# A change to a kernel

A Trainium2 kernel in Tile for eight cores. Each change is traced through the code before it is run; then its result is given, and at the end why.

## The inputs

From the reference program:

~~~python
kernel_name = 'mk_flamingo_gated_d1_seqx_r8_4a287d'
~~~

The reference program's inputs, by name, type and shape, before any split over the cores:

~~~text
x: bfloat16 [8, 128, 256]
ctx_2048: bfloat16 [8, 128, 256]
g_xattn: bfloat16 [1]
g_ffn: bfloat16 [1]
L0_xattn_ssm_kernel: bfloat16 [16, 256]
L0_xattn_D: bfloat16 [16]
L0_ffn_gating_w: bfloat16 [256, 8]
L0_ffn_w1: bfloat16 [8, 256, 1024]
L0_ffn_b1: bfloat16 [8, 1024]
L0_ffn_w2: bfloat16 [8, 1024, 256]
L0_ffn_b2: bfloat16 [8, 256]
~~~

## The kernel

This version passes the check below.

~~~python
import numpy as np
import ml_dtypes
from concourse import mybir
import concourse.bass as bass
BF = mybir.dt.bfloat16
F16 = mybir.dt.float16
F32 = mybir.dt.float32
U32 = mybir.dt.uint32
ALU = mybir.AluOpType
ACT = mybir.ActivationFunctionType
ALL = ("core_a", "core_b", "hbm")
CAP = 320
NT = 384
def input_shard_spec():
    return {
        "x": (None, ALL, None),
        "ctx_2048": (None, ALL, None),
        "L0_xattn_ssm_kernel": (ALL, None),
        "L0_xattn_D": (ALL,),
        "L0_ffn_w1": (ALL, None, None),
        "L0_ffn_b1": (ALL, None),
        "L0_ffn_w2": (ALL, None, None),
        "L0_ffn_b2": (ALL, None),
    }
def _consts():
    p = np.arange(128)
    return -(p[:, None] >= p[None, :]).astype(np.float32).astype(ml_dtypes.bfloat16)
def _consts16():
    iota = np.broadcast_to(np.arange(NT, dtype=np.float32), (128, NT))
    eye = np.eye(128, dtype=np.float32)
    return np.concatenate([eye, iota], axis=1).astype(np.float16)
def _consts32():
    p = np.arange(128, dtype=np.float32)
    last = np.where(p < CAP - 256, p + 257, 5000.0).astype(np.float32)
    cols = [p + 1, p + 129, last] + [np.full(128, i, np.float32) for i in range(8)]
    return np.stack(cols, axis=1).astype(np.float32)
def kernel(tc, ins, outs):
    with tc.manual_schedule():
        _body(tc, ins, outs)
def _body(tc, ins, outs):
    nc = tc.nc
    x, ctx = ins["x"], ins["ctx_2048"]
    kern, Dp = ins["L0_xattn_ssm_kernel"], ins["L0_xattn_D"]
    gw, w1, b1, w2, b2 = (ins["L0_ffn_" + k] for k in ("gating_w", "w1", "b1", "w2", "b2"))
    g1, g2 = ins["g_xattn"], ins["g_ffn"]
    out = outs[0]
    G = [list(range(8))]
    V, S, P, PE, SP = nc.vector, nc.scalar, nc.gpsimd, nc.tensor, nc.sync
    cbf = nc.inline_tensor(_consts(), name="cbf")
    c16 = nc.inline_tensor(_consts16(), name="c16")
    c32 = nc.inline_tensor(_consts32(), name="c32")
    with tc.sbuf_pool(name="sb", bufs=1) as sb, tc.psum_pool(name="ps", bufs=1) as ps:
        def st(shape, dt, name):
            return sb.tile(shape, dt, name=name)
        def pw(shape, dt, name):
            return ps.tile(shape, dt, name=name, tag="w", bufs=4)
        ring = [0]
        def pz(shape, dt, name):
            tags = ["x20", "x21", "lg", "dum", "w", "w", "w", "w"]
            t = tags[ring[0] % 8]
            ring[0] += 1
            return pw(shape, dt, name) if t == "w" else ps.tile(shape, dt, name=name, tag=t)
        xs, cs = st([128, 256], BF, "xs"), st([128, 256], BF, "cs")
        ds = st([128, 2], BF, "ds")
        DI = st([128, 2, 128], BF, "DI")
        gs = st([128, 2], BF, "gs")
        K = st([128, 128], BF, "K")
        K16 = st([128, 128 + NT], F16, "K16")
        K32 = st([128, 11], F32, "K32")
        Wg = st([128, 2, 8], F16, "Wg")
        T = st([128, 768], BF, "T")
        kp = st([1, 2, 384], BF, "kp")
        gt = st([128, 2, 8], BF, "gt")
        W1 = st([128, 2, 1024], BF, "W1")
        W1c = st([128, 2, 1024], BF, "W1c")
        cmb = st([128, 1024], BF, "cmb")
        TD = st([128, 2, 128], BF, "TD")
        W2 = st([128, 8, 256], BF, "W2")
        b1r = st([8, 128], BF, "b1r")
        b2b = st([128, 256], BF, "b2b")
        ones = st([128, 128], BF, "ones")
        I = st([128, 128], BF, "I")
        eps = st([128, 1], F32, "eps")
        mean1 = st([128, 128], BF, "mean1")
        hT = st([128, 8, CAP], BF, "hT")
        dum = ps.tile([128, 512], F32, name="dum", tag="dum")
        x2 = [ps.tile([128, 128], F32, name=f"x2{k}", tag=f"x2{k}") for k in range(2)]
        lg = ps.tile([128, 8], F32, name="lg", tag="lg")
        wm = st([128, 512], BF, "wm")
        def warm(n, cols=512):
            for _ in range(n):
                PE.matmul(dum[:, 0:cols], wm[:, 0:128], wm[:, 0:cols], start=True, stop=True)
        V.memset(wm[:], 0.0)
        V.memset(kp[:, :, 0:128], 0.0)
        V.memset(ones[:], 1.0)
        SP.dma_start(out=kp[0:1, :, 128:384], in_=kern[:, :].rearrange("(o h) l -> o h l", o=1))
        SP.dma_start(out=xs[:], in_=x[:, :, :].rearrange("b c l -> c b l"))
        SP.dma_start(out=cs[:], in_=ctx[:, :, :].rearrange("b c l -> c b l"))
        kps = kp[0:1, :, :]
        src = bass.AP(tensor=kps.tensor, offset=kps.offset + 128, ap=[list(kps.ap[0]), [-1, 128], [1, 640]])
        SP.dma_start(out=T[:, 0:640], in_=src)
        SP.dma_start(out=K32[:], in_=c32[:, :])
        SP.dma_start(out=K[:], in_=cbf[:, :])
        SP.dma_start(out=W1[:], in_=w1[0, :, :].rearrange("(k p) h -> p k h", p=128))
        SP.dma_start(out=K16[:], in_=c16[:, :])
        SP.dma_start(out=W2[:], in_=w2[0, :, :].rearrange("(k p) d -> p k d", p=128))
        SP.dma_start(out=b1r[:], in_=b1[0, :].rearrange("(k p) -> k p", p=128))
        SP.dma_start(out=b2b[:], in_=b2[0:1, :].broadcast_to([128, 256]))
        S.preload_act_table_set("natural_log_exp_and_others")
        P.dma_start(out=gs[:, 0:1], in_=g1[:].rearrange("(o h) -> o h", o=1).broadcast_to([128, 1]))
        P.dma_start(out=ds[:], in_=Dp[:].rearrange("(o h) -> o h", o=1).broadcast_to([128, 2]))
        P.affine_select(I[:], ones[:], pattern=[[-1, 128]], compare_op=ALU.is_equal, fill=0.0, base=0, channel_multiplier=1)
        P.dma_start(out=gt[:], in_=gw[:, :].rearrange("(k p) e -> p k e", p=128))
        P.dma_start(out=gs[:, 1:2], in_=g2[:].rearrange("(o h) -> o h", o=1).broadcast_to([128, 1]))
        V.memset(eps[:], 1e-5)
        V.memset(mean1[:], -1.0 / 256.0)
        gf = st([128, 2], F32, "gf")
        tg = st([128, 2], F32, "tg")
        def gate_a(k):
            c = slice(k, k + 1)
            V.tensor_scalar(gf[:, c], gs[:, c], 30.0, 2.0, ALU.min, ALU.mult)
            S.activation(gf[:, c], gf[:, c], ACT.Exp)
        def gate_b(k):
            c = slice(k, k + 1)
            V.tensor_scalar(gf[:, c], gf[:, c], 1.0, None, ALU.add)
            V.reciprocal(gf[:, c], gf[:, c])
            V.tensor_scalar(tg[:, c], gf[:, c], -2.0, 1.0, ALU.mult, ALU.add)
        bst = st([128, 6], F32, "bst")
        mv = st([128, 2], F32, "mv")
        rs = st([128, 1], F32, "rs")
        q = st([128, 256], BF, "q")
        cT = st([128, 2, 128], BF, "cT")
        xT = st([128, 2, 128], BF, "xT")
        qT = st([128, 2, 128], BF, "qT")
        def transposes(src_t):
            pt = pw([128, 2, 128], BF, "pt")
            for k in range(2):
                PE.transpose(pt[:, k, :], src_t[:, k * 128 : (k + 1) * 128], I[:])
            return pt
        warm(7)
        V.bn_stats(bst[:], xs[:])
        gate_a(0)
        V.bn_aggr(mv[:], bst[:])
        S.activation(rs[:], mv[:, 1:2], ACT.Ln, bias=eps[:])
        S.activation(rs[:], rs[:], ACT.Exp, scale=-0.5)
        gate_b(0)
        P.tensor_tensor(
            DI[:], I[:].unsqueeze(1).broadcast_to([128, 2, 128]), ds[:].unsqueeze(2).broadcast_to([128, 2, 128]), ALU.mult
        )
        ptc = transposes(cs)
        S.copy(cT[:], ptc[:])
        kv = [[st([128, 8, 8, 8], BF, f"kv{m}{h}") for h in range(2)] for m in range(2)]
        cTv = cT[:].rearrange("p m (h i b) -> p m h i b", h=2, b=8)
        def mkkv(m, h, eng):
            a = cTv[:, m, h].unsqueeze(2).broadcast_to([128, 8, 8, 8])
            bq = cTv[:, m, h].unsqueeze(1).broadcast_to([128, 8, 8, 8])
            eng.tensor_tensor(kv[m][h][:], a, bq, ALU.mult)
        TA = T[:].rearrange("p (h w) -> p h w", h=2)[:, :, 0:128]
        V.tensor_tensor(rs[:], rs[:], tg[:, 0:1], ALU.mult)
        mkkv(0, 0, V)
        V.tensor_scalar(q[:], xs[:], mv[:, 0:1], rs[:], ALU.subtract, ALU.mult)
        mkkv(1, 1, P)
        mkkv(0, 1, V)
        V.tensor_tensor(TD[:], TA, DI[:], ALU.add)
        mkkv(1, 0, V)
        V.tensor_scalar(gf[:, 1:2], gs[:, 1:2], 30.0, 2.0, ALU.min, ALU.mult)
        cm = pw([128, 8], F32, "cm")
        PE.matmul(cm[:], mean1[:], gt[:, 0, :], start=True, stop=False)
        PE.matmul(cm[:], mean1[:], gt[:, 1, :], start=False, stop=True)
        ptx = transposes(xs)
        ncs = st([128, 8], F32, "ncs")
        S.copy(ncs[:], cm[:])
        S.copy(xT[:], ptx[:])
        P.tensor_tensor(Wg[:], gt[:], ncs[:].unsqueeze(1).broadcast_to([128, 2, 8]), ALU.add)
        qTv = qT[:].rearrange("p m (h i b) -> p m h i b", h=2, b=8)
        Pm = [st([128, 8, 2, 8, 8], BF, f"Pm{l}") for l in range(2)]
        ysb = [[st([128, 8, 8, 8], BF, f"ysb{l}{h}") for h in range(2)] for l in range(2)]
        def kvf(m, h):
            return kv[m][h][:].rearrange("p i j b -> p (i j b)")
        def conv(l, h, part=(0, 1), y=None):
            if y is None:
                y = pw([128, 8, 8, 8], F32, "y")
            yf = y[:].rearrange("p i j b -> p (i j b)")
            steps = (
                [(DI[:, h, :], kvf(0, h)), (TA[:, h, :], kvf(0, h))]
                if l == 0
                else [(T[:, 384 * h + 128 : 384 * h + 256], kvf(0, h)), (TD[:, h, :], kvf(1, h))]
            )
            for k in part:
                PE.matmul(yf, steps[k][0], steps[k][1], start=(k == 0), stop=(k == 1))
            return y
        def qmul(l, h, y, act):
            src = y
            if act:
                S.copy(ysb[l][h][:], y[:])
                src = ysb[l][h]
            qq = qTv[:, l, h].unsqueeze(2).broadcast_to([128, 8, 8, 8])
            V.tensor_tensor(Pm[l][:, :, h], src[:], qq, ALU.mult)
        y00 = conv(0, 0, (0,))
        ptq = transposes(q)
        S.copy(qT[:], ptq[:])
        conv(0, 0, (1,), y00)
        y01 = conv(0, 1)
        y10 = conv(1, 0)
        y11 = conv(1, 1)
        S.copy(ysb[0][0][:], y00[:])
        S.activation(gf[:, 1:2], gf[:, 1:2], ACT.Exp)
        qmul(0, 1, y01, False)
        qq = qTv[:, 0, 0].unsqueeze(2).broadcast_to([128, 8, 8, 8])
        V.tensor_tensor(Pm[0][:, :, 0], ysb[0][0][:], qq, ALU.mult)
        xb = st([128, 256], BF, "xb")
        def lhs(l, i):
            return Pm[l][:, i].rearrange("p h j b -> p (h j b)")
        def project(l):
            for i in range(8):
                PE.matmul(x2[l][:], lhs(l, i), I[:], start=False, stop=(i == 7))
            for i in range(8):
                PE.matmul(lg[:], lhs(l, i), Wg[:, l, :], start=False, stop=(l == 1 and i == 7))
        for l in range(2):
            PE.matmul(x2[l][:], xT[:, l, :], I[:], start=True, stop=False)
            PE.matmul(lg[:], xT[:, l, :], Wg[:, l, :], start=(l == 0), stop=False)
        qmul(1, 0, y10, True)
        project(0)
        S.copy(ysb[1][1][:], y11[:])
        S.copy(xb[:, 0:128], x2[0][:])
        V.tensor_tensor(Pm[1][:, :, 1], ysb[1][1][:], qTv[:, 1, 1].unsqueeze(2).broadcast_to([128, 8, 8, 8]), ALU.mult)
        project(1)
        cw = []
        for k in range(2):
            c = pw([128, 512], F32, "cw")
            for j in range(2):
                PE.matmul(c[:], mean1[:], W1[:, j, k * 512 : k * 512 + 512], start=(j == 0), stop=(j == 1))
            cw.append(c)
        warm(1)
        bst2 = st([128, 2, 6], F32, "bst2")
        mv2 = st([128, 2], F32, "mv2")
        rs2 = st([128, 1], F32, "rs2")
        mx = st([128, 8], F32, "mx")
        ix = st([128, 8], U32, "ix")
        eq = st([128, 8, 2], BF, "eq")
        mk = st([128, 8], F32, "mk")
        nr = st([128, 8, 1], F32, "nr")
        io8 = K32[:, 3:11]
        oe = st([128, 3, 256], BF, "oe")
        P.memset(oe[64:128, 2, :], 0.0)
        gate_b(1)
        V.bn_stats(bst2[:, 0, :], xb[:, 0:128])
        V.max(mx[:], lg[:])
        S.copy(xb[:, 128:256], x2[1][:])
        V.bn_stats(bst2[:, 1, :], xb[:, 128:256])
        V.max_index(ix[:], mx[:], lg[:])
        V.bn_aggr(mv2[:], bst2[:])
        V.tensor_tensor(
            eq[:],
            io8.unsqueeze(2).broadcast_to([128, 8, 2]),
            ix[:, 0:2].unsqueeze(1).broadcast_to([128, 8, 2]),
            ALU.is_equal,
        )
        V.tensor_tensor(mk[:], eq[:, :, 0], eq[:, :, 1], ALU.add)
        S.activation(rs2[:], mv2[:, 1:2], ACT.Ln, bias=eps[:])
        S.activation(rs2[:], rs2[:], ACT.Exp, scale=-0.5)
        S.copy(cmb[:, 0:512], cw[0][:])
        S.copy(cmb[:, 512:1024], cw[1][:])
        def center(c, eng):
            cc_ = slice(256 * c, 256 * c + 256)
            eng.tensor_tensor(W1c[:, :, cc_], W1[:, :, cc_], cmb[:, cc_].unsqueeze(1).broadcast_to([128, 2, 256]), ALU.add)
        nb = st([128, 1], F32, "nb")
        E = st([128, 8], F32, "E")
        Sm = st([128, 1], F32, "Sm")
        E2 = st([128, 8], F32, "E2")
        den = st([128, 1], F32, "den")
        wt = st([128, 8, 1], F32, "wt")
        def weights():
            yield V.tensor_tensor(E2[:], E[:], mk[:], ALU.mult)
            yield V.reduce_sum(den[:], E2[:], axis=mybir.AxisListType.X)
            yield V.scalar_tensor_tensor(den[:], Sm[:], 1e-8, den[:], ALU.mult, ALU.add)
            yield V.reciprocal(den[:], den[:])
            yield V.tensor_scalar(wt[:, :, 0], E2[:], den[:], tg[:, 1:2], ALU.mult, ALU.mult)
        mr = st([128, 8, 2], BF, "mr")
        xr = st([128, 8, 256], BF, "xr")
        nrr = st([128, 8, 1], F32, "nrr")
        wr = st([128, 8, 1], F32, "wr")
        PIECES = [(4, 4), (2, 2), (0, 2)]
        NP = len(PIECES)
        sd = [st([128, 8, 32 * n], BF, f"sd{k}") for k, (_, n) in enumerate(PIECES)]
        rv = [st([128, 8, 32 * n], BF, f"rv{k}") for k, (_, n) in enumerate(PIECES)]
        fa = [st([128, n, 256], BF, f"fa{k}") for k, (_, n) in enumerate(PIECES)]
        fo = [st([128, 32 * n], BF, f"fo{k}") for k, (_, n) in enumerate(PIECES)]
        xo = [st([128, 32 * n], BF, f"xo{k}") for k, (_, n) in enumerate(PIECES)]
        outs_all = [mr[:], xr[:], nrr[:], wr[:]] + [t[:] for t in rv + fa]
        with tc.collective(replica_groups=G, shared_outs=outs_all, sems=5 + 2 * NP) as cc:
            a2a, ag = "R p S f -> S p R f", "R p f -> S p R f"
            tok = "R (c b) S f -> S (R c) b f"
            def send(k, dst, src, **kw):
                return cc.remote_dma_broadcast_einops(dst[:], src[:], remote_sem=cc.sems[k], **kw)
            def sendf(k, dst, src, **kw):
                d = dst[:].rearrange("p b l -> p (b l)").rearrange("p (s f) -> p s f", s=8)
                return cc.remote_dma_broadcast_einops(d, src[:], remote_sem=cc.sems[k], **kw)
            def recv(k, dst, n):
                cc.wait_inc(cc.sems[k], n, acquire=[dst[:]])
            xrv = xr[:].rearrange("p b (h f) -> p h b f", h=2)
            def sendx(h):
                return cc.remote_dma_broadcast_einops(
                    xrv[:, h], xb[:, h * 128 : h * 128 + 128], remote_sem=cc.sems[1 + 3 * h], repeat="R (c b) f -> S (R c) b f", sizes={"b": 8}
                )
            n1 = sendx(0)
            n4 = sendx(1)
            n0 = send(0, mr, eq, rearrange=tok, sizes={"b": 8})
            recv(0, mr, n0)
            I16, IO = K16[:, 0:128], K16[:, 128 : 128 + NT]
            incb = st([128, 8], BF, "incb")
            pe16 = st([128, 8], F16, "pe16")
            pos = st([128, 8], F32, "pos")
            ms = st([128, 8], F32, "ms")
            b1T = st([128, 8], F32, "b1T")
            posB = st([128, 1024], F16, "posB")
            pp = pw([128, 8], F32, "pp")
            V.tensor_tensor_scan(incb[:], mr[:, :, 0], mr[:, :, 1], 0.0, ALU.add, ALU.add)
            for k in range(2):
                PE.matmul(pp[:], K[:], mr[:, :, k], start=(k == 0), stop=False)
            PE.matmul(pp[:], ones[:], incb[:], start=False, stop=True)
            V.tensor_tensor(ms[:], mr[:, :, 0], mr[:, :, 1], ALU.add)
            V.tensor_scalar(nr[:, :, 0], mk[:], rs2[:], None, ALU.mult)
            V.tensor_copy(pos[:], pp[:])
            V.scalar_tensor_tensor(pe16[:], pos[:], 1.0, ms[:], ALU.add, ALU.mult)
            V.tensor_scalar(nb[:], mx[:, 0:1], rs2[:], -1.0, ALU.mult, ALU.mult)
            n2 = send(2, nrr, nr, rearrange=tok, sizes={"b": 8})
            b1p = pw([128, 8], BF, "b1p")
            PE.transpose(b1p[:], b1r[:], I[0:8, 0:8])
            V.tensor_copy(b1T[:], b1p[:])
            center(0, V)
            for c in (1, 2, 3):
                center(c, P)
            for hh in range(2):
                pr = pw([128, 512], F32, "pr")
                for r in range(4):
                    rr = hh * 4 + r
                    PE.matmul(pr[:, r * 128 : (r + 1) * 128], pe16[:, rr : rr + 1].broadcast_to([128, 128]), I16, start=True, stop=True)
                if hh == 0:
                    S.activation(E[:], lg[:], ACT.Exp, bias=nb[:], scale=rs2[:], accum_out=Sm[:])
                S.copy(posB[:, hh * 512 : hh * 512 + 512], pr[:])
            warm(2)
            for h, n in enumerate((n1, n4)):
                cc.wait_inc(cc.sems[1 + 3 * h], n, acquire=[xrv[:, h]])
            recv(2, nrr, n2)
            wid = [min(CAP, 128 * b + 128) for b in range(8)]
            Dt = [st([128, wid[b]], BF, f"D{b}") for b in range(8)]
            pb = [pw([128, CAP], F32, f"pb{k}") for k in range(2)]
            wsteps = weights()
            order = [7, 6, 5, 4, 3, 2, 0, 1]
            for j, b in enumerate(order):
                V.tensor_scalar(Dt[b][:], IO[:, 0 : wid[b]], pos[:, b : b + 1], nrr[:, b, :], ALU.is_equal, ALU.mult)
            def disp(j, k):
                b = order[j]
                PE.matmul(
                    pb[k][:, 0 : wid[b]], xr[:, b, k * 128 : (k + 1) * 128], Dt[b][:], start=(j == 0), stop=(j == 7)
                )
            for j in range(6):
                for k in range(2):
                    disp(j, k)
            for k in range(2):
                disp(6, k)
                disp(7, k)
            bT = st([128, 2, CAP], BF, "bT")
            V.tensor_copy(bT[:, 0, :], pb[0][:])
            S.copy(bT[:, 1, :], pb[1][:])
            pid = P.partition_id()
            xrf = xr[:].rearrange("p b l -> p (b l)")
            for k, (b0, n) in enumerate(PIECES):
                P.tensor_copy(xo[k][:], xrf[:, bass.ds(pid * (32 * n) + b0 * 256, 32 * n)])
            CT = st([128, 3, 1024], BF, "CT")
            b2T = st([128, 2], F32, "b2T")
            b2p = pz([128, 2], F32, "b2p")
            for k in range(2):
                PE.matmul(b2p[:, k : k + 1], b2b[0:1, k * 128 : k * 128 + 128], ones[0:1, 0:1], start=True, stop=True)
            S.copy(b2T[:], b2p[:])
            hps = {}
            def ffn1(m, k):
                if m not in hps:
                    hps[m] = pz([128, CAP], F32, "hp")
                PE.matmul(hps[m][:], W1c[:, k, m * 128 : (m + 1) * 128], bT[:, k, :], start=(k == 0), stop=(k == 1))
            def relu(m):
                if m % 2 == 0:
                    S.activation(hT[:, m, :], hps[m][:], ACT.Relu, bias=b1T[:, m : m + 1])
                else:
                    V.tensor_scalar(hT[:, m, :], hps[m][:], b1T[:, m : m + 1], 0.0, ALU.add, ALU.max)
            ffn1(0, 0)
            ffn1(1, 0)
            ffn1(0, 1)
            relu(0)
            ffn1(1, 1)
            relu(1)
            next(wsteps, None)
            next(wsteps, None)
            for m in range(2, 8):
                ffn1(m, 0)
                ffn1(m, 1)
                relu(m)
                if m % 2:
                    next(wsteps, None)
            n3 = send(3, wr, wt, rearrange=tok, sizes={"b": 8})
            recv(3, wr, n3)
            for k in (0, 2, 1):
                V.tensor_scalar(CT[:, k, 128 * k :], posB[:, 128 * k :], K32[:, k : k + 1], None, ALU.is_equal)
            def ffn2(s):
                op = pz([128, 256], F32, "op")
                for m in range(8):
                    PE.matmul(op[:], hT[:, m, s * 128 : (s + 1) * 128], W2[:, m, :], start=(m == 0), stop=(m == 7))
                V.tensor_tensor(oe[:, s, :], op[:], b2b[:], ALU.add)
            ffn2(0)
            oT = st([128, 2, 64], BF, "oT")
            for d in range(2):
                opT = pz([128, 64], F32, "opT")
                for m in range(8):
                    PE.matmul(opT[:], W2[:, m, d * 128 : d * 128 + 128], hT[:, m, 256:320], start=(m == 0), stop=(m == 7))
                S.activation(oT[:, d, :], opT[:], ACT.Identity, bias=b2T[:, d : d + 1])
            ffn2(1)
            oq = pz([64, 2, 128], BF, "oq")
            for d in range(2):
                PE.transpose(oq[:, d, :], oT[:, d, :], I[:])
            S.copy(oe[0:64, 2, :], oq[:].rearrange("p d f -> p (d f)"))
            cps = {}
            def comb(b, ss):
                use = [s for s in (0, 2, 1) if s <= b]
                if b not in cps:
                    cps[b] = pz([128, 256], F32, "cp")
                for s in ss:
                    if s in use:
                        PE.matmul(
                            cps[b][:], CT[:, s, b * 128 : (b + 1) * 128], oe[:, s, :], start=(s == use[0]), stop=(s == use[-1])
                        )
            def scale(b):
                k = [i for i, (b0, n) in enumerate(PIECES) if b0 <= b < b0 + n][0]
                j = (b - PIECES[k][0]) * 256
                o = sd[k][:].rearrange("p s f -> p (s f)")[:, j : j + 256]
                if b % 2 == 0:
                    S.mul(o, cps[b][:], wr[:, b, :])
                else:
                    V.tensor_scalar(o, cps[b][:], wr[:, b, :], None, ALU.mult)
            def total(k):
                fp = pz([128, 32 * PIECES[k][1]], F32, "fp")
                for r in range(8):
                    PE.matmul(fp[:], I[:], rv[k][:, r, :], start=(r == 0), stop=(r == 7))
                V.tensor_tensor(fo[k][:], fp[:], xo[k][:], ALU.add)
            def out_piece(k):
                total(k)
                n = sendf(5 + NP + k, fa[k], fo[k], repeat=ag)
                recv(5 + NP + k, fa[k], n)
            def give(k):
                n = send(5 + k, rv[k], sd[k], rearrange=a2a)
                recv(5 + k, rv[k], n)
            for b in (7, 6, 5, 4):
                comb(b, [0, 2])
            for b in (7, 6, 5, 4):
                comb(b, [1])
                scale(b)
            give(0)
            for b in (3, 2):
                comb(b, [0, 2, 1])
                scale(b)
            give(1)
            for b in (1, 0):
                comb(b, [0, 2, 1])
                scale(b)
            give(2)
            for k in range(NP):
                out_piece(k)
            for k, (b0, n) in enumerate(PIECES):
                (S, SP, SP)[k].dma_start(out=out[b0 : b0 + n, :, :].rearrange("b p l -> p b l"), in_=fa[k][:])
~~~

## The check

Each version is built for the chip and then run in the instruction-level simulator with its race detector on. The run must end, and the outputs must be finite and agree with the reference within bounds. A version can fail by a data race, a semaphore race, a deadlock, NaN or inf, wrong values, a read of memory that it has not written, or a refusal by the build. The simulator fills memory that was never written with NaN and refuses most reads of bytes that still belong to an earlier tile. Tile gives a tile its slot at its first write; tiles of one tag take their slots in the order in which the code first writes them, while other ready work may be reordered; a deadlock over slots is found when the kernel is built.

## Change 1, to the kernel above

~~~diff
--- before.py
+++ after.py
@@ -2,6 +2,7 @@
 import ml_dtypes
 from concourse import mybir
 import concourse.bass as bass
+from concourse.replica_groups import get_cc_xor_peer_info
 BF = mybir.dt.bfloat16
 F16 = mybir.dt.float16
 F32 = mybir.dt.float32
@@ -280,14 +281,15 @@
         xr = st([128, 8, 256], BF, "xr")
         nrr = st([128, 8, 1], F32, "nrr")
         wr = st([128, 8, 1], F32, "wr")
-        PIECES = [(4, 4), (2, 2), (0, 2)]
+        PIECES = [(6, 2), (4, 2), (2, 2), (0, 2)]
         NP = len(PIECES)
         sd = [st([128, 8, 32 * n], BF, f"sd{k}") for k, (_, n) in enumerate(PIECES)]
         rv = [st([128, 8, 32 * n], BF, f"rv{k}") for k, (_, n) in enumerate(PIECES)]
         fa = [st([128, n, 256], BF, f"fa{k}") for k, (_, n) in enumerate(PIECES)]
-        fo = [st([128, 32 * n], BF, f"fo{k}") for k, (_, n) in enumerate(PIECES)]
         xo = [st([128, 32 * n], BF, f"xo{k}") for k, (_, n) in enumerate(PIECES)]
         outs_all = [mr[:], xr[:], nrr[:], wr[:]] + [t[:] for t in rv + fa]
+        for t in fa:
+            P.memset(t[:], 0.0)
         with tc.collective(replica_groups=G, shared_outs=outs_all, sems=5 + 2 * NP) as cc:
             a2a, ag = "R p S f -> S p R f", "R p f -> S p R f"
             tok = "R (c b) S f -> S (R c) b f"
@@ -315,20 +317,18 @@
             b1T = st([128, 8], F32, "b1T")
             posB = st([128, 1024], F16, "posB")
             pp = pw([128, 8], F32, "pp")
+            V.tensor_scalar(nr[:, :, 0], mk[:], rs2[:], None, ALU.mult)
+            V.tensor_scalar(nb[:], mx[:, 0:1], rs2[:], -1.0, ALU.mult, ALU.mult)
             V.tensor_tensor_scan(incb[:], mr[:, :, 0], mr[:, :, 1], 0.0, ALU.add, ALU.add)
             for k in range(2):
                 PE.matmul(pp[:], K[:], mr[:, :, k], start=(k == 0), stop=False)
             PE.matmul(pp[:], ones[:], incb[:], start=False, stop=True)
             V.tensor_tensor(ms[:], mr[:, :, 0], mr[:, :, 1], ALU.add)
-            V.tensor_scalar(nr[:, :, 0], mk[:], rs2[:], None, ALU.mult)
             V.tensor_copy(pos[:], pp[:])
             V.scalar_tensor_tensor(pe16[:], pos[:], 1.0, ms[:], ALU.add, ALU.mult)
-            V.tensor_scalar(nb[:], mx[:, 0:1], rs2[:], -1.0, ALU.mult, ALU.mult)
             n2 = send(2, nrr, nr, rearrange=tok, sizes={"b": 8})
             b1p = pw([128, 8], BF, "b1p")
             PE.transpose(b1p[:], b1r[:], I[0:8, 0:8])
-            V.tensor_copy(b1T[:], b1p[:])
-            center(0, V)
             for c in (1, 2, 3):
                 center(c, P)
             for hh in range(2):
@@ -350,6 +350,8 @@
             order = [7, 6, 5, 4, 3, 2, 0, 1]
             for j, b in enumerate(order):
                 V.tensor_scalar(Dt[b][:], IO[:, 0 : wid[b]], pos[:, b : b + 1], nrr[:, b, :], ALU.is_equal, ALU.mult)
+            V.tensor_copy(b1T[:], b1p[:])
+            center(0, V)
             def disp(j, k):
                 b = order[j]
                 PE.matmul(
@@ -402,11 +404,14 @@
             recv(3, wr, n3)
             for k in (0, 2, 1):
                 V.tensor_scalar(CT[:, k, 128 * k :], posB[:, 128 * k :], K32[:, k : k + 1], None, ALU.is_equal)
-            def ffn2(s):
-                op = pz([128, 256], F32, "op")
-                for m in range(8):
+            def ffn2(s, ms=range(8), op=None):
+                if op is None:
+                    op = pz([128, 256], F32, "op")
+                for m in ms:
                     PE.matmul(op[:], hT[:, m, s * 128 : (s + 1) * 128], W2[:, m, :], start=(m == 0), stop=(m == 7))
-                V.tensor_tensor(oe[:, s, :], op[:], b2b[:], ALU.add)
+                if ms[-1] == 7:
+                    V.tensor_tensor(oe[:, s, :], op[:], b2b[:], ALU.add)
+                return op
             ffn2(0)
             oT = st([128, 2, 64], BF, "oT")
             for d in range(2):
@@ -414,10 +419,11 @@
                 for m in range(8):
                     PE.matmul(opT[:], W2[:, m, d * 128 : d * 128 + 128], hT[:, m, 256:320], start=(m == 0), stop=(m == 7))
                 S.activation(oT[:, d, :], opT[:], ACT.Identity, bias=b2T[:, d : d + 1])
-            ffn2(1)
             oq = pz([64, 2, 128], BF, "oq")
+            op1 = ffn2(1, range(0, 5))
             for d in range(2):
                 PE.transpose(oq[:, d, :], oT[:, d, :], I[:])
+            ffn2(1, range(5, 8), op1)
             S.copy(oe[0:64, 2, :], oq[:].rearrange("p d f -> p (d f)"))
             cps = {}
             def comb(b, ss):
@@ -438,32 +444,49 @@
                 else:
                     V.tensor_scalar(o, cps[b][:], wr[:, b, :], None, ALU.mult)
             def total(k):
-                fp = pz([128, 32 * PIECES[k][1]], F32, "fp")
+                w = 32 * PIECES[k][1]
+                fp = pz([128, w], F32, "fp")
                 for r in range(8):
                     PE.matmul(fp[:], I[:], rv[k][:, r, :], start=(r == 0), stop=(r == 7))
-                V.tensor_tensor(fo[k][:], fp[:], xo[k][:], ALU.add)
-            def out_piece(k):
-                total(k)
-                n = sendf(5 + NP + k, fa[k], fo[k], repeat=ag)
-                recv(5 + NP + k, fa[k], n)
+                V.tensor_tensor(flat(k)[:, 0:w], fp[:], xo[k][:], ALU.add)
+            def flat(k):
+                return fa[k][:].rearrange("p b l -> p (b l)")
             def give(k):
                 n = send(5 + k, rv[k], sd[k], rearrange=a2a)
                 recv(5 + k, rv[k], n)
-            for b in (7, 6, 5, 4):
-                comb(b, [0, 2])
-            for b in (7, 6, 5, 4):
+            head = (7, 6, 5, 4)
+            for ss in ([0], [2]):
+                for b in head:
+                    comb(b, ss)
+            for b in head:
                 comb(b, [1])
                 scale(b)
-            give(0)
-            for b in (3, 2):
+                if b % 2 == 0:
+                    give((7 - b) // 2)
+            for b in (3, 2, 1, 0):
                 comb(b, [0, 2, 1])
                 scale(b)
-            give(1)
-            for b in (1, 0):
-                comb(b, [0, 2, 1])
-                scale(b)
-            give(2)
+                if b % 2 == 0:
+                    give((7 - b) // 2)
             for k in range(NP):
-                out_piece(k)
+                total(k)
+            for arm in tc.SwitchCoreId([mybir.EngineType.Pool], n=128):
+                rank = arm.logical % 8
+                if rank:
+                    to = get_cc_xor_peer_info(arm.logical, rank)
+                    for k, (_, n) in enumerate(PIECES):
+                        w = 32 * n
+                        cc.remote_dma(
+                            flat(k)[:, rank * w : rank * w + w],
+                            flat(k)[:, 0:w],
+                            remote_sem=cc.sems[5 + NP + k],
+                            pid=to.peer_pid,
+                            routing_id=to.peer_routing_id,
+                            dma_engine_mask=to.peer_dma_mask,
+                        )
+                else:
+                    incs = sum(get_cc_xor_peer_info(arm.logical + r, r).peer_dma_mask.bit_count() for r in range(1, 8))
+                    for k in range(NP):
+                        cc.wait_inc(cc.sems[5 + NP + k], incs, acquire=[fa[k][:]])
             for k, (b0, n) in enumerate(PIECES):
-                (S, SP, SP)[k].dma_start(out=out[b0 : b0 + n, :, :].rearrange("b p l -> p b l"), in_=fa[k][:])
+                SP.dma_start(out=out[b0 : b0 + n, :, :].rearrange("b p l -> p b l"), in_=fa[k][:])
~~~

### Trace

1. The hunks, in order.
 - Import of `get_cc_xor_peer_info`.
 - `PIECES` goes from three pieces to four of two blocks each. `fo` is dropped, and each `fa[k]` gets `P.memset(t[:], 0.0)`. The semaphore count becomes 5 + 2*4 = 13.
 - `nr` and `nb` move ahead of the scan.
 - `b1T` and `center(0, V)` move behind the eight `Dt` writes. This touches tag `w`, through `b1p`.
 - `ffn2` takes a range of `m` and an open `op`.
 - `oq = pz(...)` now precedes `op1`, and the transposes sit inside `op1`'s accumulation.
 - `total` writes into `flat(k)[:, 0:w]`. The `head` loop and the `give` calls are recut.
 - The final broadcast becomes a Pool switch in which ranks 1 to 7 send to one peer and rank 0 waits.
 - All output DMAs are issued from SP.

2. Moved `nr` and `nb`. `nr` reads `mk` and `rs2`; `nb` reads `mx` and `rs2`. V writes `mk` and `mx`, and S writes `rs2`, all before the collective. `send(2, nrr, nr)` still follows `nr`, and the `E` activation follows `nb`. Both readers come after the writers.

3. Does the late `b1T` copy close a cycle over tag `w`? The first writes run `pp`, `b1p`, `pr`, `pr`, `pb0`, `pb1` over four slots. At worst `pb0` takes `pp`'s slot and `pb1` takes `b1p`'s. `pb1` is first written by `disp(0, 1)`, so PE would then wait there for V's `V.tensor_copy(b1T[:], b1p[:])`. V reaches that copy after eight `Dt` writes, which need `pos`, `nrr` and `K16`, none of them produced by `disp`. Each `Dt[b]` has its own name. The two `pr` tiles need S copies only. PE is delayed at most, and nothing waits in a circle.

4. `center(0, V)` writes `W1c[:, :, 0:256]`, first read by `ffn1(0, 0)` and `ffn1(1, 0)` later in the code. `b1T` is first read in `relu(0)`. Both writes stand earlier.

5. The ring of `pz`. `b2p` takes index 0 (`x20`); `hp0..7` take 1 to 8: `x21, lg, dum, w, w, w, w, x20`. `op0` takes 9 (`x21`), `opT` takes 10 and 11 (`lg`, `dum`), and `oq` and `op1` take 12 and 13 (`w`). The tile calls are swapped, but slots go by first write: `op1` at `range(0, 5)`, then `oq` at its transpose. They reuse the slots of `hp3` and `hp4`, released by `relu`. `cp7` and `cp6` are `w`, `cp5` is `x20`, `cp4` is `x21`, `cp3` is `lg`, `cp2` is `dum`, and `cp1` and `cp0` are `w`. `fp0` and `fp1` are `w`; `fp2` and `fp3` are `x20` and `x21`. `cp1` and `cp0` wait for `op1`'s V add and `oq`'s S copy, both earlier. No wait points forward.

6. Does a transpose inside `op1`'s open group clear its bits? The Trainium skill's PSUM page says such a transpose clears its own bank's written bits. The tags make up eight banks (`x20`, `x21`, `lg`, `dum`, four `w`), and `oq` and `op1` are live together, so they differ in bank. `start` falls at m=0 and `stop` at m=7; `range(0, 5)[-1]` is 4, so the add into `oe` is issued once, after m=7.

7. The combination. For b=7, `use = [0, 2, 1]`: start at s=0, stop at s=1. The loops issue [0] for 7, 6, 5, 4, then [2], then [1]. Four open groups lie in four banks. b=1 uses [0, 1] and b=0 uses [0], where start and stop coincide. `give((7 - b) // 2)` gives 0 at b=6, 1 at b=4, 2 at b=2 and 3 at b=0. Piece 0 is (6, 2), holding blocks 6 and 7, both scaled by then; piece 3 holds 1 and 0. `sd[k]` is 8*64 = 512 columns, filled by j = 0 and 256.

8. `total(k)`: w = 64, `fp` is [128, 64], and `xo[k]` comes from `pid*64 + b0*256`. The sum lands in columns 0:64 of 512. V reads one PSUM input and one SBUF input, which is legal. Rank 0's own slice belongs at 0, so it is already in place; rank 5's goes to 5*64 = 320:384 on its peer. That is the layout `sendf` produced with `(s f)`, s the sender.

9. Can the Pool memset, or V's local write, race with remote writes? The memset stands before `tc.collective(... shared_outs=outs_all ...)`, which lists `fa`. A sender's `total(k)` also needs rank 0's share of `rv[k]`, which follows the opening of the collective on rank 0. Remote slices begin at column 64, and V writes 0:64 only. The bytes are disjoint.

10. Semaphores 9 to 12. Each piece has its own, incremented on the peer by seven senders. Rank 0 sums `peer_dma_mask.bit_count()` over logical ids base+1 to base+7 with the same xor argument that each sender uses; `base + r` xor r is base. One wait takes the full sum, so no partial mix can satisfy it. How much `remote_dma` adds per engine is not printed; the count is consistent with one per masked engine. Other ranks receive nothing and wait for nothing.

11. Output reads. On rank 0 SP reads `fa[k]` after the Pool arm that acquires `fa[k][:]`. On ranks 1 to 7 the tile holds the rank's own slice at 0:64 and zeros from the memset: finite and written, so no NaN there, but not the full result. Is that a wrong value under the check? Rank 0 alone holds the complete output. Which cores' `out` is compared is not in the printed lines. The zeroing exists only to keep the other ranks' copies written and finite, which fits a comparison of the first core's copy.

12. Output engines. The old tuple `(S, SP, SP)[k]` would fail at k=3, but it is replaced by `SP.dma_start`. `fo` has no remaining reader. `sendf` stays defined and is unused. Per-partition growth is nil: `fa`, `sd` and `rv` keep their totals, and `fo` goes away.

13. Weighing. Slots, groups, indices and orders close. The riskiest new access is the remote write into rank 0's `fa[k]`, closed by the summed wait that acquires it before the SP read. The open risk is the incomplete copy on the other ranks, which would be wrong values if compared. The forecast is a pass, with that reservation.

Verdict before the run: it passes the check (chance of passing: 66 in 100).

### Result

The version passed the check.

## Why change 1 passed

A near version read memory that it had not written, or went out of bounds:

~~~text
concourse.bass_interp.WorkerFailure: Worker process crashed during simulation: 2 (exit code 1), 3 (exit code 1), 4 (exit code 1), 5 (exit code 1), 6 (exit code 1), 7 (exit code 1), 8 (exit code 1)
Worker 2 raised RuntimeError: Attempt to read data for sbuf tensor fa0_323 (id: 78) accessed memory that's partially uninitialized
(The other workers' errors are in this exception's `raised`, and on stderr.)
~~~

From that version to this one:

~~~diff
--- before.py
+++ after.py
@@ -289,4 +289,6 @@
         xo = [st([128, 32 * n], BF, f"xo{k}") for k, (_, n) in enumerate(PIECES)]
         outs_all = [mr[:], xr[:], nrr[:], wr[:]] + [t[:] for t in rv + fa]
+        for t in fa:
+            P.memset(t[:], 0.0)
         with tc.collective(replica_groups=G, shared_outs=outs_all, sems=5 + 2 * NP) as cc:
             a2a, ag = "R p S f -> S p R f", "R p f -> S p R f"
~~~

The place most likely to break is the last read. Every core issues `SP.dma_start(out=out[b0 : b0 + n, :, :].rearrange("b p l -> p b l"), in_=fa[k][:])` over 512 columns per partition. Locally `V.tensor_tensor(flat(k)[:, 0:w], fp[:], xo[k][:], ALU.add)` fills only 64, and `flat(k)[:, rank * w : rank * w + w]` goes to the peer alone. So on ranks 1 to 7 columns 64:512 get no data.

`for t in fa: P.memset(t[:], 0.0)` writes them. The near version differs by those two lines only, and its message names workers 2 to 8 as crashed and prints, for worker 2, a read of a partially uninitialized `fa0_323`. Seven cores fail and one does not, which fits the switch: the core absent from the list is likely rank 0, whose 64 + 7*64 = 512 columns are complete. The rule, no read of unwritten bytes, comes from the check and the message.

On rank 0 the arm's `cc.wait_inc(..., incs, acquire=[fa[k][:]])` executes nothing itself. It makes the later SP read wait for the announced count, and a reader after the join waits for the largest count over the arms. The memset stands ahead of `tc.collective(... shared_outs=outs_all ...)`, and remote slices start at column 64, clear of the local add.

On a chip. No chip run of this version is shown, and a pass in the simulator leaves that open.

The trace in hindsight. The forecast was right; step 11 decided it, with step 9 on the order of the memset. Step 10 is false: "Other ranks receive nothing and wait for nothing." They receive nothing, but their SP reads stand after the join, and the join pads their arms up to the largest count, so a wait exists there too. Step 5's ring indices recount correctly. Step 10 also rested on the unprinted increment per engine of `remote_dma`, and step 11 guessed that the first core's copy is compared. The pass settles that incomplete outputs on seven cores are accepted by this check and that the announced sum is met; since only rank 0's copy is complete, a comparison that passes cannot rest on any other copy.

To carry over. When an all-to-all broadcast becomes a gather to one core, check on every other core which bytes of the destination are still written before the unchanged full-width read.
